# A change to a kernel

A Trainium2 kernel in raw Bass. Each change is traced through the code before it is run; then its result is given, and at the end why.

## The inputs

From the reference program:

~~~python
kernel_name = 'mk_flamingo_gated_d2_seqx_r8_8a2b3d'
~~~

The reference program's inputs, by name, type and shape:

~~~text
x: float32 [16, 64, 256]
ctx_1024: float32 [16, 64, 128]
mask_BxS2_bf1: bool [16, 64]
g_xattn: float32 [2]
g_ffn: float32 [2]
L0_xattn_Wq: float32 [256, 256]
L0_xattn_bq: float32 [256]
L0_xattn_Wk: float32 [128, 256]
L0_xattn_bk: float32 [256]
L0_xattn_Wv: float32 [128, 256]
L0_xattn_bv: float32 [256]
L0_xattn_Wkv_dca: float32 [128, 512]
L0_xattn_bkv_dca: float32 [512]
L0_xattn_qn_w: float32 [16]
L0_xattn_qn_b: float32 [16]
L0_xattn_kn_w: float32 [16]
L0_xattn_kn_b: float32 [16]
L0_xattn_kn_dca_w: float32 [16]
L0_xattn_kn_dca_b: float32 [16]
L0_xattn_Wo: float32 [256, 256]
L0_xattn_bo: float32 [256]
L0_ffn_gate_w: float32 [16, 256]
L0_ffn_Wg: float32 [16, 256, 64]
L0_ffn_Wu: float32 [16, 256, 64]
L0_ffn_Wd: float32 [16, 64, 256]
L0_ffn_sWg: float32 [256, 64]
L0_ffn_sWu: float32 [256, 64]
L0_ffn_sWd: float32 [64, 256]
L0_ffn_shared_gate_w: float32 [256, 1]
L1_xattn_Wq: float32 [256, 2048]
L1_xattn_Wk: float32 [128, 1024]
L1_xattn_Wv: float32 [128, 1024]
L1_xattn_Wo: float32 [2048, 256]
L1_ffn_lut: float32 [16]
L1_ffn_gate_idx: int32 [688, 256]
L1_ffn_up_idx: int32 [688, 256]
L1_ffn_down_idx: int32 [256, 688]
~~~

## The kernel

This version passes the check below. Parts that the changes do not touch are left out, as marked.

~~~python
from contextlib import ExitStack
import numpy as np
import concourse.bass as bass
from concourse import mybir
ALU = mybir.AluOpType
ACT = mybir.ActivationFunctionType
F32 = mybir.dt.float32
F32R = mybir.dt.float32r
BF16 = mybir.dt.bfloat16
I32 = mybir.dt.int32
U32 = mybir.dt.uint32
U8 = mybir.dt.uint8
AX = mybir.AxisListType.X
P = 128
B, S, D = 16, 64, 256
DV = 128
GROUPS = 4
TG = B * S // GROUPS
BG = TG // S
TILES = TG // P
# ... lines 21 to 26 left out
E, F, TOPK = 16, 64, 4
EC = E * F // P
NL = E + 2
H1, HD1, KV1 = 16, 128, 8
HALF = H1 // 2
PAIRS1 = HALF // 2
# ... lines 33 to 40 left out
MASKED = 1e30
NVEC = D + D
NVK = 2 * D
NCOL = 6
NWA = 2 * DC * D + 4 * D
NWC = DC * D + 2 * D
GB = 2 * DC * 4 * F + 2 * D
NWS = DC * 2 * F + D + DC * NL
GCW = HG * D + HG // 2 * 2 * DV + HG * D
NCONST = P + 2 + E
# ... lines 51 to 62 stand in the diff
    ctx = ExitStack()
    with ctx:
        def sb(name, shape, dt=F32):
            return ctx.enter_context(nc.sbuf_tensor(name, shape, dt))[:]
        def sem(name):
            return ctx.enter_context(nc.semaphore(name))
        def signals(phase, **per_group):
            return {k: Signal(sem(f"{phase}_{k}"), n) for k, n in per_group.items()}
        ps = ctx.enter_context(nc.psum_tensor("ps", [P, 8, 512], F32))[:]
        x = sb("x", [P, GROUPS * TILES, D])
        ctx_T = sb("ctx_T", [P, B * S])
        ctx_n = sb("ctx_n", [P, TILES, DV])
# ... lines 75 to 83 left out
        mask_rows = sb("mask_rows", [1, 2, TG], BF16)
# ... lines 85 to 92 left out
        xT_hi = sb("xT_hi", [P, DC, TG], F32R)
        xT_lo = sb("xT_lo", [P, DC, TG], F32R)
# ... lines 95 to 100 left out
        with nc.sbuf_tensor("workA", [P, 13248], F32) as early, \
                nc.sbuf_tensor("workAr", [P, 4 * TG + 2 * DC * TG], F32R) as early_r:
            workA, workAr = early[:], early_r[:]
        wM_hi = sb("wM_hi", [P, H1, D], F32R)
# ... lines 105 to 108 left out
        workr = sb("workr", [P, 8 * TG + NSEL], F32R)
# ... lines 110 to 148 left out
        waited = sem("waited")
        const_in, gates_in, x0_in, x_in, ctxT_in, vec_in, lut_in, mask_in = (
            sem(n) for n in ("const_in", "gates_in", "x0_in", "x_in", "ctxT_in", "vec_in", "lut_in", "mask_in"))
        wA1_in, wA2_in, wS_in, sel_in, setup_pool, setup_act, setup_dve, out_done = (
            sem(n) for n in ("wA1_in", "wA2_in", "wS_in", "sel_in", "setup_pool", "setup_act", "setup_dve", "out_done"))
        front = signals("front", stat=4, var_ready=1, rstd_ready=1, xn_ready=2, xT_done=1, hi_ready=1, lo_ready=1)
        A = signals("A", dve=4, act=1, ctx_hi=2, ctx_lo=2, kv_done=2, q_done=1, kv_ready=6, q_ready=1,
# ... lines 156 to 158 left out
                    o_done=1, o_biased=1, x_done=1, prep_hi=1, prep_lo=1)
        centred, wA_hi_ready, wA_lo_ready = sem("centred"), sem("wA_hi_ready"), sem("wA_lo_ready")
        A_prep_in = sem("A_prep_in")
        CH = EC + 1
        Bp = signals("B", dve=12, logits_done=1, shifted=1, exp_ready=1, gate_ready=1, comb_ready=2,
                     combT_done=1, combT_hi=1, combT_lo=1, gu_done=CH, tanh_ready=CH, h1=CH, h2=CH, bc_done=CH,
                     h3=CH, h_hi=CH, h_lo=CH, out_done=1, x_done=TILES, join_done=4, join_hi=4, join_lo=4)
        B_prep_in = sem("B_prep_in")
        C = signals("C", mask_ready=2, ctx_masked=TILES, cx_hi=1, cx_lo=1, q_done=2 * PAIRS1, q_ready=2 * PAIRS1,
                    scores_done=4, maxed=4, shifted=4, exp_ready=4, summed=4, recip_ready=4, probs_ready=4,
                    pT_done=4, pT_hi=4, pT_lo=4, z_done=2 * BG, z_hi=2 * BG, z_lo=2 * BG, out_done=2, x_done=2,
                    bits=4 * 3, level1=8 * 3, chosen=3 * 3, dec_hi=3, dec_lo=3)
# ... lines 171 to 176 stand in the diff
            for t in range(TILES):
                dve.wait_ge(*front["stat"].at(f, t + 1))
                dve.sem_inc(waited, 1)
                nc.vector.bn_aggr(mv[:, t, :], stats[:, t, :]).then_inc(*front["stat"].up())
            dve.wait_ge(*front["stat"].at(f, 4))
            nc.vector.tensor_scalar(ve, mv[:, :, 1], 1e-5, None, ALU.add).then_inc(*front["var_ready"].up())
        def front_norm(dve, f, g):
            dve.wait_ge(*front["rstd_ready"].at(f, 1))
            for t in range(TILES):
                nc.vector.tensor_scalar(xn[:, t, :], x[:, g * TILES + t, :], mv[:, t, 0:1], rstd[:, t:t + 1],
# ... lines 187 to 193 left out
        def turn(src, to):
            for c in range(DC):
                for t in range(TILES):
                    last = nc.tensor.transpose(ps[:, to, c * TG + t * P:c * TG + (t + 1) * P],
# ... lines 198 to 214 left out
        def mm3(out, l_hi, l_lo, r_hi, r_lo, start, stop, loose=False):
            for i, (l, r) in enumerate(((l_hi, r_hi), (l_hi, r_lo), (l_lo, r_hi))):
                last = nc.tensor.matmul(out, l, r, start=start and i == 0, stop=stop and i == 2)
            return last
# ... lines 219 to 231 left out
        kx = take(DC * BG * PAIRS0 * S).rearrange("p (k a n) -> p k a n", a=PAIRS0, n=S)
        qx = take(2 * DC * TG).rearrange("p (k h n) -> p k h n", h=2, n=S)
# ... lines 234 to 237 left out
        ctxm = [take_r(TG).rearrange("p (b n) -> p b n", b=BG) for _ in range(4)]
        aT_hi, aT_lo = (take_r(DC * TG).rearrange("p (c n) -> p c n", c=DC) for _ in range(2))
        def ctx_rows(g, lo, hi):
            return ctx_T[:, bass.ds(g * TG, TG)].rearrange("p (b n) -> p b n", b=BG)[:, :, lo:hi]
        def pe_A_kv(pe, n):
            pe.wait_ge(*A["ctx_hi"].at(n, 2))
            pe.wait_ge(*A["ctx_lo"].at(n, 2))
            for t in range(TILES):
                m = [c.rearrange("p b n -> p (b n)")[:, t * P:(t + 1) * P] for c in ctxm]
                mm3(ps[:, 4 + t, :], m[0], m[1], wkv_hi, wkv_lo, True, False)
                mm3(ps[:, 4 + t, :], m[2], m[3], wkvd_hi, wkvd_lo, False, True).then_inc(*A["kv_done"].up())
        def pe_A_q(pe, n):
            x_split(pe, n)
            for t in range(TILES):
                for c in range(DC):
                    last = mm3(ps[:, 6, t * D:(t + 1) * D], xT_hi[:, c, t * P:(t + 1) * P],
                               xT_lo[:, c, t * P:(t + 1) * P], wq_hi[:, c, :], wq_lo[:, c, :], c == 0, c == DC - 1)
            last.then_inc(*A["q_done"].up())
        def pe_A_turn(pe, n):
            pe.wait_ge(*A["scaled"].at(n, 1))
            for k in range(2):
                for c in range(DC):
                    for t in range(TILES):
                        last = nc.tensor.transpose(ps[:, 4 + k, c * TG + t * P:c * TG + (t + 1) * P],
                                                   qk4[:, t, k, c * P:(c + 1) * P], ident)
                last.then_inc(*A["qT_done"].up())
        def pe_A_scores(pe, n, t):
            pe.wait_ge(*A["kT_ready"].at(n, 2 * PAIRS0))
            pe.wait_ge(*A["qx_ready"].at(n, 2))
            for c in range(DC):
                o = ps[:, 2 * t + c, :].rearrange("p (a b n) -> p a b n", a=PAIRS0, b=2)
                for b in range(2):
                    k = c * BG + 2 * t + b
# ... lines 271 to 276 left out
        def act_A_square(act, n):
            act.wait_ge(*A["kv_ready"].at(n, 4))
            act.wait_ge(*A["q_ready"].at(n, 1))
# ... lines 280 to 304 left out
        def dve_A_q(dve, n):
            dve.wait_ge(*A["q_done"].at(n, 1))
            nc.vector.tensor_tensor(qk4[:, :, 0, :], ps[:, 6, :].rearrange("p (t n) -> p t n", t=TILES),
                                    bc_mid(bq, TILES), ALU.add).then_inc(*A["q_ready"].up())
# ... lines 309 to 358 left out
        def pe_A_out(pe, g):
            pe.wait_ge(*A["an_hi"].at(g, 1))
            pe.wait_ge(*A["an_lo"].at(g, 1))
            for t in range(TILES):
                for c in range(DC):
                    last = mm3(ps[:, 7, t * D:(t + 1) * D], aT_hi[:, c, t * P:(t + 1) * P],
# ... lines 365 to 409 left out
        def dve_A_add(dve, g):
# ... lines 411 to 415 left out
            nc.vector.scalar_tensor_tensor(out=xg, in0=an, scalar=tg[:, 0:1], in1=xg, op0=ALU.mult,
                                           op1=ALU.add).then_inc(*A["x_done"].up())
# ... lines 418 to 436 left out
        def pe_A(pe, g, more):
            n = g + 1
            if more:
                pe_A_kv(pe, n)
                pe_A_q(pe, n)
            pe_A_probs(pe, g, 0)
            if more:
                pe.wait_ge(*A["q_ready"].at(n, 1))
            pe_A_values(pe, g, 0)
            if more:
# ... lines 447 to 452 stand in the diff
                pe_A_scores(pe, n, 0)
            pe_A_turn_out(pe, g)
# ... lines 455 to 461 stand in the diff
            front_upper(act, 1, 7)
            act_A_square(act, 0)
            act_A_guess(act, 0)
            act.wait_ge(wS_in, 16)
            nc.scalar.copy(wS_hi, stage[:, GB:GB + NWS]).then_inc(setup_act, 1)
            act.wait_ge(sel_in, 16)
            nc.scalar.copy(sel.rearrange("p k n -> p (k n)"), stage[0:E + 1, 0:NSEL]).then_inc(setup_act, 1)
            act_A_qk(act, 0)
        def act_A(act, g, more):
# ... lines 471 to 474 left out
            act_A_exp(act, g, 0)
            if more:
                act_A_square(act, n)
                act_A_guess(act, n)
            act_A_exp(act, g, 1)
            act_A_probs(act, g, 0)
            if more:
                act_A_qk(act, n)
                front_upper(act, g + 2, 1)
# ... lines 484 to 490 stand in the diff
                    dve.wait_ge(*((wA1_in, 16), (vec_in, 16 * 6))[i])
                n = v.shape[1] // HD0
                h, mean = v.rearrange("p (h n) -> p h n", n=HD0), gsum[:, 0:n]
                nc.vector.tensor_reduce(mean, h, AX, ALU.add).then_inc(centred, 1)
                dve.wait_ge(centred, 3 * i + 1)
                nc.vector.tensor_scalar(mean, mean, 1.0 / HD0, None, ALU.mult).then_inc(centred, 1)
                dve.wait_ge(centred, 3 * i + 2)
                nc.vector.tensor_tensor(h, h, bc_last(mean, HD0), ALU.subtract).then_inc(centred, 1)
                dve.wait_ge(centred, 3 * i + 3)
# ... lines 500 to 532 left out
        def dve_A(dve, g, more):
# ... lines 534 to 553 left out
            if more:
                dve_A_values(dve, n)
            dve_A_add(dve, g)
            dve.wait_ge(*A["x_done"].at(g, 1))
        def pool_A_start(pool):
            front_pool(pool, 0)
            front_pool(pool, 1)
        def pool_A(pool, g, more):
            pool_A_prep(pool, g)
            pool_A_scale(pool, g, 0)
# ... lines 564 to 570 stand in the diff
            sp.sem_inc(waited, 1)
            sp.wait_ge(*A["prep_lo"].at(g, 1))
            sp.sem_inc(waited, 1)
        take = carver(work)
        lgs = take(TILES * NL).rearrange("p (t n) -> p t n", t=TILES)
        m8, ixf = (take(TILES * 8).rearrange("p (t n) -> p t n", t=TILES) for _ in range(2))
        ix = take(TILES * 8).bitcast(U32).rearrange("p (t n) -> p t n", t=TILES)
        ex, chosen, wsel = (take(TILES * E).rearrange("p (t n) -> p t n", t=TILES) for _ in range(3))
        comb = take(TILES * (E + 1)).rearrange("p (t n) -> p t n", t=TILES)
        eq = take(TILES * E * TOPK).rearrange("p (t n k) -> p t n k", t=TILES, k=TOPK)
        wsum, wrec, whalf, sgate = (take(TILES) for _ in range(4))
        th, h1, h2, h3 = ([take(TG) for _ in range(3)] for _ in range(4))
        take_r = carver(workr)
# ... lines 584 to 590 stand in the diff
        wvT = stage[:, HG * D + HG // 2 * DV:HG * D + HG * DV].rearrange("p (h n) -> p h n", h=HG // 2)
        wo1 = stage[:, HG * D + HG * DV:GCW].rearrange("p (h n) -> p h n", h=HG)
        JOIN = ((wM_hi, wM_lo), (wM_hi, wM_lo), (wN_hi, wN_lo), (wN_hi, wN_lo))
        def rows_B(k):
            return P if k < EC else F
        def gate_of(k):
            return ps[:, (3, 4, 1)[k % 3], 0:TG]
        def up_of(k):
            return ps[:, (3, 4, 1)[k % 3], TG:2 * TG]
        def up_B(k):
            return up_of(k) if k < EC else gate_of(k)[F:2 * F]
        def spread_of(k):
            return ps[:, (5, 2)[k % 2], 0:TG]
        def pe_B(pe, g):
            x_split(pe, 4 + g)
            for t in range(TILES):
                for c in range(DC):
                    last = mm3(logits[:, t * NL:(t + 1) * NL], xT_hi[:, c, t * P:(t + 1) * P],
# ... lines 609 to 616 stand in the diff
                        for c in range(DC):
                            last = mm3(o, w_hi[:, k // 2, c, col],
                                       w_lo[:, k // 2, c, col], xT_hi[:, c, :], xT_lo[:, c, :], c == 0, c == DC - 1)
                else:
                    for c in range(DC):
                        last = mm3(gate_of(k), sgu_hi[:, c, :], sgu_lo[:, c, :], xT_hi[:, c, :],
                                   xT_lo[:, c, :], c == 0, c == DC - 1)
                last.then_inc(*Bp["gu_done"].up())
            def spread(k):
                if k >= 2:
                    pe.wait_ge(*Bp["h3"].at(g, k - 1))
                o = spread_of(k)
                nc.tensor.matmul(o, sel[:, k, :], combT_hi, start=True, stop=False)
                nc.tensor.matmul(o, sel[:, k, :], combT_lo, start=False, stop=True).then_inc(*Bp["bc_done"].up())
            def down(k):
                pe.wait_ge(*Bp["h_hi"].at(g, k + 1))
                pe.wait_ge(*Bp["h_lo"].at(g, k + 1))
                n = rows_B(k)
                d_hi, d_lo = (ed_hi[:, k // 2, k % 2, :], ed_lo[:, k // 2, k % 2, :]) if k < EC else (sd_hi, sd_lo)
                for t in range(TILES):
                    last = mm3(ps[:, 6 + t, 0:D], h_hi[k % 3][0:n, t * P:(t + 1) * P],
                               h_lo[k % 3][0:n, t * P:(t + 1) * P], d_hi, d_lo, k == 0, k == EC)
                return last
# ... lines 640 to 645 stand in the diff
                    h = 2 * (r % 2) + i
                    for c in range(DC) if r < 2 else ():
                        last = nc.tensor.matmul(ps[:, 0, i * D + c * DV:i * D + (c + 1) * DV],
                                                wqT[:, h, c * P:(c + 1) * P], wkT[:, h // 2, :], start=True, stop=True)
                    if r >= 2:
                        last = nc.tensor.matmul(ps[:, 0, i * D:(i + 1) * D], wvT[:, h // 2, :],
                                                wo1[:, h, :], start=True, stop=True)
                last.then_inc(*Bp["join_done"].up())
            gate_up(0)
# ... lines 655 to 660 stand in the diff
            last.then_inc(*Bp["combT_done"].up())
            pe.wait_ge(*Bp["combT_hi"].at(g, 1))
            pe.wait_ge(*Bp["combT_lo"].at(g, 1))
            spread(0)
            spread(1)
            for k in range(3, EC + 1):
                gate_up(k)
                down(k - 3)
                spread(k - 1)
                if k in (3, 5, 7):
                    join(k // 2)
            down(EC - 2)
            spread(EC)
            pe.wait_ge(*Bp["join_lo"].at(g, 4))
# ... lines 675 to 681 stand in the diff
                n = rows_B(k)
                nc.scalar.activation(th[k % 3][0:n], gate_of(k)[0:n], ACT.Tanh,
                                     scale=0.5).then_inc(*Bp["tanh_ready"].up())
            def upper(k):
                act.wait_ge(*Bp["h3"].at(g, k + 1))
                n = rows_B(k)
                nc.scalar.copy(h_hi[k % 3][0:n], h3[k % 3][0:n]).then_inc(*Bp["h_hi"].up())
            def join(r):
                act.wait_ge(*Bp["join_done"].at(g, r + 1))
                w = JOIN[r][0][:, bass.ds(g * HG + 2 * (r % 2), 2), :]
# ... lines 692 to 697 left out
            join(0)
            tanh(2)
            act.wait_ge(*Bp["combT_done"].at(g, 1))
            nc.scalar.copy(combT_hi, combT).then_inc(*Bp["combT_hi"].up())
            upper(0)
            for k in range(3, EC + 1):
                tanh(k)
                upper(k - 2)
                if k in (3, 5, 7):
                    join(k // 2)
# ... lines 708 to 714 stand in the diff
                n = rows_B(k)
                dve.wait_ge(*Bp["tanh_ready"].at(g, k + 1))
                nc.vector.scalar_tensor_tensor(out=h1[k % 3][0:n], in0=th[k % 3][0:n], scalar=1.0,
                                               in1=gate_of(k)[0:n], op0=ALU.add,
                                               op1=ALU.mult).then_inc(*Bp["h1"].up())
                dve.wait_ge(*Bp["h1"].at(g, k + 1))
                nc.vector.tensor_tensor(h2[k % 3][0:n], h1[k % 3][0:n], up_B(k), ALU.mult).then_inc(*Bp["h2"].up())
            def weighted(k):
                n = rows_B(k)
                dve.wait_ge(*Bp["h2"].at(g, k + 1))
                dve.wait_ge(*Bp["bc_done"].at(g, k + 1))
                nc.vector.tensor_tensor(h3[k % 3][0:n], h2[k % 3][0:n], spread_of(k)[0:n],
                                        ALU.mult).then_inc(*Bp["h3"].up())
# ... lines 728 to 733 left out
            nc.vector.tensor_copy(lgs, logits.rearrange("p (t n) -> p t n", t=TILES)
                                  ).then_inc(*Bp["dve"].up())
            dve.wait_ge(*Bp["dve"].last(g))
            dve.sem_inc(waited, 1)
# ... lines 738 to 783 left out
            for t in range(TILES):
                xt = x[:, g * TILES + t, :]
                nc.vector.scalar_tensor_tensor(out=xt, in0=ps[:, 6 + t, 0:D], scalar=tg[:, 1:2], in1=xt,
                                               op0=ALU.mult, op1=ALU.add).then_inc(*Bp["x_done"].up())
            dve.wait_ge(*Bp["x_done"].at(g, TILES))
        def pool_B(pool, g):
            front_pool(pool, 5 + g)
            for k in range(EC + 1):
                n = rows_B(k)
# ... lines 793 to 799 stand in the diff
            sp.sem_inc(waited, 1)
            sp.wait_ge(*Bp["join_done"].at(g, 4))
            sp.sem_inc(waited, 1)
        take = carver(work)
        qt = take(PAIRS1 * 2 * TG).rearrange("p (j b h n) -> p j b h n", j=PAIRS1, b=BG, h=2)
        pC = take(2 * 512).rearrange("p (s k n) -> p s k n", s=2, k=8)
        mxC, smC, rcC = (take(4 * 8).rearrange("p (s n) -> p s n", s=4) for _ in range(3))
        bits = take(4 * RMAX).bitcast(I32).rearrange("p (b n) -> p b n", b=4)
        lev = take(8 * RMAX).rearrange("p (j n) -> p j n", j=8)
        take_r = carver(workr)
        pT_hi, pT_lo = (take_r(TILES * 512).rearrange("p (t n) -> p t n", t=TILES) for _ in range(2))
        cx_hi, cx_lo = (take_r(TILES * DV).rearrange("p (t n) -> p t n", t=TILES) for _ in range(2))
        z_hi, z_lo = (shared_r[:, i * HALF * TG:(i + 1) * HALF * TG].rearrange("p (h n) -> p h n", h=HALF)
# ... lines 813 to 818 stand in the diff
        ctx_g = stage[:, sum(ROUNDS):sum(ROUNDS) + TG]
        def decoded(w, g, r):
            if r < 2:
                return w[r][:, :, bass.ds(g * IG, IG)]
            return w[2][:, :, bass.ds(g * DG, DG)]
        def shape_r(v, r):
            return v.rearrange("p (c n) -> p c n", c=DC if r < 2 else FC)
        def pe_C(pe, g):
            x_split(pe, 8 + g)
            def queries(u):
                for j in range(PAIRS1):
                    n = u * PAIRS1 + j
                    if n >= 2:
                        pe.wait_ge(*C["q_ready"].at(g, n - 1))
# ... lines 833 to 839 stand in the diff
            def scores(u):
                if u == 0:
                    pe.wait_ge(*C["mask_ready"].at(g, 2))
                for s in range(2):
                    if u:
                        pe.wait_ge(*C["shifted"].at(g, s + 1))
                    nc.tensor.matmul(ps[:, 3 + s, :], ones_row, mask_rows.rearrange("p a n -> p (a n)"),
                                     start=True, stop=False)
                    pe.wait_ge(*C["q_ready"].at(g, u * PAIRS1 + 2 * s + 2))
                    for jj in range(2):
                        for b in range(BG):
                            k = jj * BG + b
# ... lines 852 to 855 left out
            def turn_probs(u, s):
                n = 2 * u + s
                pe.wait_ge(*C["probs_ready"].at(g, n + 1))
                if n >= 2:
                    pe.wait_ge(*C["pT_lo"].at(g, n - 1))
                for k in range(4):
                    last = nc.tensor.transpose(ps[:, TURNED[s], k * P:(k + 1) * P],
                                               pC[:, s, 2 * k:2 * k + 2, :].rearrange("p a b -> p (a b)"), ident)
                last.then_inc(*C["pT_done"].up())
            def mix(u):
                if u == 0:
                    pe.wait_ge(*C["cx_lo"].at(g, 1))
                    pe.wait_ge(*C["q_ready"].last(g))
                pe.wait_ge(*C["pT_lo"].at(g, 2 * u + 2))
                for t in range(TILES):
                    for b in range(2):
                        n = u * BG + 2 * t + b
                        if n >= 3:
                            pe.wait_ge(*C["z_lo"].at(g, n - 2))
                        r = slice(S * b, S * b + S)
                        mm3(z_of(n), cx_hi[r, t, :], cx_lo[r, t, :], pT_hi[r, t, :], pT_lo[r, t, :],
# ... lines 877 to 884 stand in the diff
                               z_lo[:, h, t * P:(t + 1) * P], wN_hi[:, hh, :], wN_lo[:, hh, :],
                               h == 0, h == HALF - 1)
                if t == TILES - 1:
                    last.then_inc(*C["out_done"].up())
            queries(0)
            scores(0)
            queries(1)
            turn_probs(0, 0)
            turn_probs(0, 1)
            scores(1)
            mix(0)
            output(0, 0)
            turn_probs(1, 0)
            turn_probs(1, 1)
            output(0, 1)
            front_pe(pe, 9 + g, 3)
# ... lines 901 to 907 stand in the diff
                    n = u * PAIRS1 + j
                    act.wait_ge(*C["q_done"].at(g, n + 1))
# ... lines 910 to 916 stand in the diff
                v = split_tokens(pC[:, s])
                nc.scalar.activation(v, v, ACT.Exp, scale=HD1 ** -0.5).then_inc(*C["exp_ready"].up())
            def upper_probs(u):
                for s in range(2):
                    act.wait_ge(*C["pT_done"].at(g, 2 * u + s + 1))
                    dst = pT_hi.rearrange("p t (j n) -> p t j n", j=PAIRS1)[:, :, 2 * s:2 * s + 2, :]
                    nc.scalar.copy(dst.rearrange("p t j n -> p j t n"),
                                   ps[:, TURNED[s], :].rearrange("p (j t n) -> p j t n", j=2, t=2)
                                   ).then_inc(*C["pT_hi"].up())
            def upper_z(u, k):
                act.wait_ge(*C["z_done"].at(g, u * BG + k + 1))
                if u and k == 0:
                    act.wait_ge(*C["out_done"].at(g, 1))
                nc.scalar.copy(z_hi[:, :, k * S:(k + 1) * S],
                               z_of(u * BG + k).rearrange("p (h n) -> p h n", h=HALF)).then_inc(*C["z_hi"].up())
# ... lines 932 to 941 left out
            act.wait_ge(*C["ctx_masked"].at(g, TILES))
            nc.scalar.copy(split_tokens(cx_hi), split_tokens(ctx_n)).then_inc(*C["cx_hi"].up())
            queries(0)
            level1(0)
            exps(0, 0)
            exps(0, 1)
            queries(1)
            upper_decoded(0)
            level1(1)
# ... lines 951 to 958 stand in the diff
            level1(2)
            upper_probs(1)
            front_upper(act, 9 + g, 3)
# ... lines 962 to 968 stand in the diff
                                    .broadcast_to([1, 2, TG]), -1.0, MASKED, ALU.add, ALU.mult
                                    ).then_inc(*C["mask_ready"].up())
            nc.vector.tensor_copy(ctx_g, ctx_T[:, bass.ds(g * TG, TG)]).then_inc(*C["mask_ready"].up())
            dve.wait_ge(C_nat_in, g * 16 + 16)
            for t in range(TILES):
                nc.vector.tensor_scalar(ctx_n[:, t, :], ctx_n[:, t, :], mask_n[:, bass.ds(g * TILES + t, 1)], None,
                                        ALU.mult).then_inc(*C["ctx_masked"].up())
            def shift(u, s):
                n = 2 * u + s
# ... lines 978 to 991 left out
            def lower_probs(u):
                for s in range(2):
                    dve.wait_ge(*C["pT_hi"].at(g, 2 * u + s + 1))
                    lo, hi = (v.rearrange("p t (j n) -> p t j n", j=PAIRS1)[:, :, 2 * s:2 * s + 2, :]
# ... lines 996 to 998 left out
            def lower_z(u, k):
                dve.wait_ge(*C["z_hi"].at(g, u * BG + k + 1))
                nc.vector.tensor_tensor(z_lo[:, :, k * S:(k + 1) * S],
                                        z_of(u * BG + k).rearrange("p (h n) -> p h n", h=HALF),
                                        z_hi[:, :, k * S:(k + 1) * S].bitcast(F32),
                                        ALU.subtract).then_inc(*C["z_lo"].up())
            def add(u):
                dve.wait_ge(*C["out_done"].at(g, u + 1))
                if u:
                    dve.wait_ge(*C["x_done"].at(g, 1))
                xg = x[:, bass.ds(g * TILES, TILES), :]
                nc.vector.scalar_tensor_tensor(out=xg, in0=ps[:, 2, :].rearrange("p (t n) -> p t n", t=TILES),
                                               scalar=tg[:, 2:3], in1=xg, op0=ALU.mult,
                                               op1=ALU.add).then_inc(*C["x_done"].up())
# ... lines 1013 to 1022 left out
            def choose(r):
                n = ROUNDS[r]
                dve.wait_ge(*C["level1"].at(g, 8 * r + 8))
                for i, step in enumerate((1, 2, 4)):
# ... lines 1027 to 1032 left out
                    dve.sem_inc(waited, 1)
                    nc.vector.copy_predicated(left, m, right).then_inc(*C["chosen"].up())
            take_bits(0)
            front_norm(dve, 9 + g, after(g))
            dve.wait_ge(*C["cx_hi"].at(g, 1))
            nc.vector.tensor_tensor(split_tokens(cx_lo), split_tokens(ctx_n), split_tokens(cx_hi).bitcast(F32),
                                    ALU.subtract).then_inc(*C["cx_lo"].up())
            shift(0, 0)
            shift(0, 1)
            sums(0, 0)
            sums(0, 1)
            choose(0)
            take_bits(1)
# ... lines 1046 to 1057 stand in the diff
            add(0)
            front_lower(dve, 9 + g, 3)
            for k in range(BG):
                lower_z(1, k)
            choose(2)
            add(1)
            dve.wait_ge(*C["x_done"].at(g, 2))
        def pool_C(pool, g):
            front_pool(pool, 9 + g)
            def scale(u):
# ... lines 1068 to 1072 left out
            def level1(r):
                n = ROUNDS[r]
                pool.wait_ge(*C["bits"].at(g, 4 * r + 1))
                if r:
                    pool.wait_ge(*C["dec_lo"].at(g, r))
                pool.sem_inc(waited, 1)
# ... lines 1079 to 1081 left out
            def lower(r):
                pool.wait_ge(*C["dec_hi"].at(g, r + 1))
                nc.gpsimd.tensor_tensor(decoded((fg_lo, fu_lo, fd_lo), g, r), shape_r(lev[:, 0, 0:ROUNDS[r]], r),
                                        decoded((fg_hi, fu_hi, fd_hi), g, r).bitcast(F32),
                                        ALU.subtract).then_inc(*C["dec_lo"].up())
            level1(0)
            scale(0)
            lower(0)
            level1(1)
            scale(1)
            lower(1)
# ... lines 1093 to 1099 stand in the diff
            sp.wait_ge(C_nat_in, g * 16 + 16)
            sp.sem_inc(waited, 1)
            sp.wait_ge(C_idx_in, g * 16 + 16)
            sp.sem_inc(waited, 1)
            sp.wait_ge(*C["cx_lo"].at(g, 1))
            sp.sem_inc(waited, 1)
            sp.wait_ge(*C["bits"].at(g, 4 * 3))
            sp.sem_inc(waited, 1)
        take = carver(work)
        fth, fh1, fh3 = ([take(TG) for _ in range(3)] for _ in range(3))
        take_r = carver(workr)
        fh_hi, fh_lo = ([take_r(TG) for _ in range(3)] for _ in range(2))
        def rows_D(k):
            return P if k < FC - 1 else FLAST
# ... lines 1114 to 1121 stand in the diff
                                   w_lo[:, c, k * P:(k + 1) * P], xT_hi[:, c, :], xT_lo[:, c, :], c == 0, c == DC - 1)
# ... lines 1123 to 1128 stand in the diff
                    last = mm3(ps[:, 6 + t, 0:D], fh_hi[k % 3][0:n, t * P:(t + 1) * P],
                               fh_lo[k % 3][0:n, t * P:(t + 1) * P], fd_hi[0:n, k, :], fd_lo[0:n, k, :],
                               k == 0, k == FC - 1)
                return last
            gate_up(0)
            gate_up(1)
            for k in range(2, FC):
                gate_up(k)
                down(k - 2)
            if more:
# ... lines 1139 to 1145 stand in the diff
                act.wait_ge(*Dp["gu_done"].at(g, k + 1))
                nc.scalar.activation(fth[k % 3][0:n], gate_of(k)[0:n], ACT.Tanh,
                                     scale=0.5).then_inc(*Dp["tanh_ready"].up())
            def upper(k):
                n = rows_D(k)
                act.wait_ge(*Dp["h3"].at(g, k + 1))
                nc.scalar.copy(fh_hi[k % 3][0:n], fh3[k % 3][0:n]).then_inc(*Dp["h_hi"].up())
            tanh(0)
            for k in range(1, FC):
                tanh(k)
                upper(k - 1)
# ... lines 1157 to 1163 stand in the diff
            for k in range(FC):
                n = rows_D(k)
                dve.wait_ge(*Dp["tanh_ready"].at(g, k + 1))
                nc.vector.scalar_tensor_tensor(out=fh1[k % 3][0:n], in0=fth[k % 3][0:n], scalar=1.0,
                                               in1=gate_of(k)[0:n], op0=ALU.add,
                                               op1=ALU.mult).then_inc(*Dp["h1"].up())
                dve.wait_ge(*Dp["h1"].at(g, k + 1))
                nc.vector.scalar_tensor_tensor(out=fh3[k % 3][0:n], in0=fh1[k % 3][0:n], scalar=0.5,
                                               in1=up_of(k)[0:n], op0=ALU.mult,
                                               op1=ALU.mult).then_inc(*Dp["h3"].up())
            if more:
                front_lower(dve, 13 + g, 0)
            dve.wait_ge(*Dp["out_done"].at(g, 1))
            for t in range(TILES):
                xt = x[:, g * TILES + t, :]
                nc.vector.scalar_tensor_tensor(out=xt, in0=ps[:, 6 + t, 0:D], scalar=tg[:, 3:4], in1=xt,
                                               op0=ALU.mult, op1=ALU.add).then_inc(*Dp["x_done"].up())
            dve.wait_ge(*Dp["x_done"].at(g, TILES))
        def pool_D(pool, g, more):
            if more:
                front_pool(pool, 13 + g)
            for k in range(FC):
                n = rows_D(k)
# ... lines 1187 to 1193 stand in the diff
                         x[:, bass.ds(g * TILES, TILES), :]).then_inc(out_done, 16)
        block = ctx.enter_context(nc.Block())
        @block.sync
        def _(sp):
            xr = a["x"].rearrange("t p n -> p t n")
            sp.dma_start(stage[:, 0:NWC], a["wA"][:, 0:NWC]).then_inc(wA1_in, 16)
            sp.dma_start(x[:, 0:TILES, :], xr[:, 0:TILES, :]).then_inc(x0_in, 16)
            sp.dma_start(stage[:, NWC:NWA], a["wA"][:, NWC:NWA]).then_inc(wA2_in, 16)
            sp.dma_start(const, a["const"]).then_inc(const_in, 16)
            sp.dma_start(ctx_T, a["ctx_T"]).then_inc(ctxT_in, 16)
# ... lines 1204 to 1224 left out
            with sp.Fori(0, GROUPS) as g:
                sp_D(sp, g)
            sp.wait_ge(out_done, 16 * GROUPS)
        @block.tensor
        def _(pe):
            pe.wait_ge(const_in, 16)
            pe.wait_ge(wA_lo_ready, 2)
            pe_A_start(pe)
            with pe.Fori(0, GROUPS - 1) as g:
                pe_A(pe, g, True)
# ... lines 1235 to 1245 stand in the diff
        @block.scalar
        def _(act):
            act.wait_ge(wA2_in, 16)
            nc.scalar.copy(wA_hi[:, NWC:], stage[:, NWC:NWA]).then_inc(wA_hi_ready, 1)
            act.wait_ge(centred, 6)
            nc.scalar.copy(wA_hi[:, 0:NWC], stage[:, 0:NWC]).then_inc(wA_hi_ready, 1)
            act.wait_ge(ctxT_in, 16)
            act.wait_ge(const_in, 16)
            act.wait_ge(setup_pool, 4)
            act_A_start(act)
            act.wait_ge(gates_in, 16)
            nc.scalar.activation(tg, gates, ACT.Tanh).then_inc(setup_act, 1)
# ... lines 1258 to 1273 stand in the diff
            dve_A(dve, GROUPS - 1, False)
            dve.wait_ge(const_in, 16)
            with dve.Fori(0, GROUPS) as g:
                dve_B(dve, g)
            pad = [w[:, :, INTER:FC * P].bitcast(F32) for w in (fg_hi, fg_lo, fu_hi, fu_lo)]
            for w in pad:
                nc.vector.memset(w, 0.0).then_inc(setup_dve, 1)
            with dve.Fori(0, GROUPS) as g:
                dve_C(dve, g)
            with dve.Fori(0, GROUPS - 1) as g:
                dve_D(dve, g, True)
            dve_D(dve, GROUPS - 1, False)
        @block.gpsimd
        def _(pool):
            nc.gpsimd.memset(expo, -0.5).then_inc(setup_pool, 1)
            nc.gpsimd.memset(workAr[:, 0:4 * TG].bitcast(F32), 0.0).then_inc(setup_pool, 1)
            nc.gpsimd.memset(kx.rearrange("p k a n -> p (k a n)"), 0.0).then_inc(setup_pool, 1)
            nc.gpsimd.memset(vz.rearrange("p t k b n -> p (t k b n)"), 0.0).then_inc(setup_pool, 1)
            pool.wait_ge(setup_pool, 4)
            pool_A_start(pool)
# ... lines 1294 to 1304 stand in the diff
        for name, phase, times in (("A", A, 2), ("B", Bp, 1), ("C", C, 1), ("D", Dp, 2)):
            for key, s in phase.items():
                assert s.n == times * s.per_group, (name, key, s.n, s.per_group)
def laid_out(i):
    f = {}
    f["x"] = i["x"].reshape(GROUPS * TILES, P, D)
    c = i["ctx_1024"].reshape(B * S, DV)
    f["ctx_T"] = c.T
    f["ctx_n"] = c.reshape(GROUPS * TILES, P, DV)
    def chunks(w):
# ... lines 1315 to 1318 left out
    wkv = np.stack([wkv.reshape(DV, 2, D), i["L0_xattn_Wkv_dca"].reshape(DV, 2, D)], axis=2).reshape(DV, -1)
# ... lines 1320 to 1337 left out
    k, v = (i[n].reshape(DV, GROUPS, HG // 2, HD1).transpose(1, 3, 2, 0).reshape(GROUPS, P, -1)
# ... lines 1339 to 1374 left out
~~~

## The check

Each version is built for the chip and then run in the instruction-level simulator with its race detector on. The run must end, and the outputs must be finite and agree with the reference within bounds. A version can fail by a data race, a semaphore race, a deadlock, NaN or inf, wrong values, a read of memory that it has not written, or a refusal by the build. The simulator fills memory that was never written with NaN and refuses most reads of bytes that still belong to an earlier tile.

## Change 1, to the kernel above

~~~diff
--- before.py
+++ after.py
@@ -51,12 +51,15 @@
 NSEL = (EC + 1) * P
 class Signal:
     def __init__(self, sem, per_group):
-        self.sem, self.per_group, self.n = sem, per_group, 0
+        self.sem, self.per_group, self.n, self.base = sem, per_group, 0, 0
+    def start_at(self, base):
+        self.base = base
+        return self.sem, base
     def up(self):
         self.n += 1
         return self.sem, 1
     def at(self, g, n):
-        return self.sem, g * self.per_group + n
+        return self.sem, g * self.per_group + (n + self.base)
     def last(self, g):
         return self.at(g, self.n)
 def build(nc, a):
@@ -171,6 +174,8 @@
         C_nat_in, C_idx_in = sem("C_nat_in"), sem("C_idx_in")
         Dp = signals("D", gu_done=FC, tanh_ready=FC, h1=FC, h3=FC, h_hi=FC, h_lo=FC, out_done=1,
                      x_done=TILES)
+        free_at_start = [s.start_at(n) for s, n in ((A["x_done"], 1), (Bp["x_done"], 1), (C["x_done"], 1),
+                                                    (Dp["x_done"], 1), (Bp["h2"], 3), (Dp["h3"], 3))]
         def front_stats(dve, f, g):
             for t in range(TILES):
                 nc.vector.bn_stats(stats[:, t, :], x[:, g * TILES + t, :]).then_inc(*front["stat"].up())
@@ -447,6 +452,7 @@
                 pe_A_turn(pe, n)
                 front_pe(pe, g + 2, 1)
             pe_A_probs(pe, g, 1)
+            pe.wait_ge(*A["x_done"].at(g, 0))
             pe_A_values(pe, g, 1)
             if more:
                 pe.wait_ge(*front["lo_ready"].at(g + 2, 1))
@@ -455,7 +461,6 @@
             if more:
                 pe_A_scores(pe, n, 1)
             pe_A_out(pe, g)
-            pe.wait_ge(*A["x_done"].at(g, 1))
         def act_A_start(act):
             act_A_ctx(act, 0)
             front_upper(act, 0, 7)
@@ -484,7 +489,6 @@
             act_A_probs(act, g, 1)
             act_A_an(act, g)
             act_A_upper(act, g)
-            act.wait_ge(*A["x_done"].at(g, 1))
         def dve_A_start(dve):
             for i, v in enumerate((stage[:, 0:NWC], bq, bkv[:, 0:D])):
                 if i < 2:
@@ -564,7 +568,6 @@
             if more:
                 front_pool(pool, g + 2)
             pool_A_scale(pool, g, 1)
-            pool.wait_ge(*A["x_done"].at(g, 1))
         def sp_A(sp, g):
             sp.dma_start(stage[:, 0:GB], a["wB"][bass.ds(g, 1)].rearrange("o p n -> p (o n)")).then_inc(A_prep_in, 16)
             sp.wait_ge(A_prep_in, g * 16 + 16)
@@ -584,7 +587,7 @@
         h_hi, h_lo = ([take_r(TG) for _ in range(3)] for _ in range(2))
         combT_hi, combT_lo = (take_r(TG)[0:E + 1] for _ in range(2))
         sel = take_r((EC + 1) * P)[0:E + 1].rearrange("p (k n) -> p k n", k=EC + 1)
-        logits = ps[:, 7, TG:TG + TILES * NL]
+        logits = ps[:, 0, 0:TILES * NL]
         combT = ps[0:E + 1, 6, TG:2 * TG]
         wqT, wkT = stage[:, 0:HG * D].rearrange("p (h n) -> p h n", h=HG), \
             stage[:, HG * D:HG * D + HG // 2 * DV].rearrange("p (h n) -> p h n", h=HG // 2)
@@ -609,8 +612,7 @@
                                xT_lo[:, c, t * P:(t + 1) * P], wr_hi[:, c, :], wr_lo[:, c, :], c == 0, c == DC - 1)
             last.then_inc(*Bp["logits_done"].up())
             def gate_up(k):
-                if k >= 3:
-                    pe.wait_ge(*Bp["h2"].at(g, k - 2))
+                pe.wait_ge(*Bp["h2"].at(g, k - 2))
                 if k < EC:
                     col = slice(k % 2 * P, k % 2 * P + P)
                     for o, w_hi, w_lo in ((gate_of(k), eg_hi, eg_lo), (up_of(k), eu_hi, eu_lo)):
@@ -640,6 +642,7 @@
             def join(r):
                 if r == 0:
                     pe.wait_ge(B_prep_in, g * 16 + 16)
+                    pe.wait_ge(*Bp["dve"].at(g, 1))
                 if r:
                     pe.wait_ge(*Bp["join_lo"].at(g, r))
                 for i in range(2):
@@ -655,6 +658,7 @@
             gate_up(1)
             join(0)
             gate_up(2)
+            pe.wait_ge(*Bp["x_done"].at(g, 0))
             pe.wait_ge(*Bp["comb_ready"].at(g, 2))
             for t in range(TILES):
                 last = nc.tensor.transpose(combT[:, t * P:(t + 1) * P], comb[:, t, :], ident)
@@ -675,7 +679,6 @@
             front_pe(pe, 5 + g, 0)
             down(EC - 1)
             down(EC).then_inc(*Bp["out_done"].up())
-            pe.wait_ge(*Bp["x_done"].at(g, TILES))
         def act_B(act, g):
             def tanh(k):
                 act.wait_ge(*Bp["gu_done"].at(g, k + 1))
@@ -708,7 +711,6 @@
             upper(EC - 1)
             front_upper(act, 5 + g, 0)
             upper(EC)
-            act.wait_ge(*Bp["x_done"].at(g, TILES))
         def dve_B(dve, g):
             front_stats(dve, 5 + g, after(g))
             def gated(k):
@@ -793,7 +795,6 @@
                 pool.wait_ge(*Bp["h_hi"].at(g, k + 1))
                 nc.gpsimd.tensor_tensor(h_lo[k % 3][0:n], h3[k % 3][0:n], h_hi[k % 3][0:n].bitcast(F32),
                                         ALU.subtract).then_inc(*Bp["h_lo"].up())
-            pool.wait_ge(*Bp["x_done"].at(g, TILES))
         def sp_B(sp, g):
             sp.dma_start(stage, a["wC"][bass.ds(g, 1)].rearrange("o p n -> p (o n)")).then_inc(B_prep_in, 16)
             sp.wait_ge(B_prep_in, g * 16 + 16)
@@ -813,6 +814,8 @@
                       for i in range(2))
         idx = stage[:, 0:sum(ROUNDS)].bitcast(I32)
         TURNED = (5, 0)
+        def q_of(n):
+            return ps[:, (1, 7)[n % 2], :]
         POOL_LEVEL1 = 5
         def z_of(n):
             return ps[:, (6, 7, 1)[n % 3], :]
@@ -833,7 +836,7 @@
                     for h in range(2):
                         hh = 2 * n + h
                         for c in range(DC):
-                            last = mm3(ps[:, 1 + n % 2, h * TG:(h + 1) * TG], wM_hi[:, hh, c * DV:(c + 1) * DV],
+                            last = mm3(q_of(n)[:, h * TG:(h + 1) * TG], wM_hi[:, hh, c * DV:(c + 1) * DV],
                                        wM_lo[:, hh, c * DV:(c + 1) * DV], xT_hi[:, c, :], xT_lo[:, c, :],
                                        c == 0, c == DC - 1)
                     last.then_inc(*C["q_done"].up())
@@ -877,8 +880,8 @@
                             True, True).then_inc(*C["z_done"].up())
             def output(u, t):
                 pe.wait_ge(*C["z_lo"].at(g, u * BG + 2 * t + 2))
-                if u and t == 0:
-                    pe.wait_ge(*C["x_done"].at(g, 1))
+                if t == 0:
+                    pe.wait_ge(*C["x_done"].at(g, u))
                 for h in range(HALF):
                     hh = u * HALF + h
                     last = mm3(ps[:, 2, t * D:(t + 1) * D], z_hi[:, h, t * P:(t + 1) * P],
@@ -901,7 +904,6 @@
             mix(1)
             output(1, 0)
             output(1, 1)
-            pe.wait_ge(*C["x_done"].at(g, 2))
         def act_C(act, g):
             def queries(u):
                 for j in range(PAIRS1):
@@ -910,7 +912,7 @@
                     if u:
                         act.wait_ge(*C["scores_done"].at(g, j // 2 + 1))
                     nc.scalar.copy(qt[:, j].rearrange("p b h n -> p h b n"),
-                                   ps[:, 1 + n % 2, :].rearrange("p (h b n) -> p h b n", h=2, b=BG)
+                                   q_of(n).rearrange("p (h b n) -> p h b n", h=2, b=BG)
                                    ).then_inc(*C["q_ready"].up())
             def exps(u, s):
                 act.wait_ge(*C["shifted"].at(g, 2 * u + s + 1))
@@ -951,8 +953,8 @@
             upper_probs(0)
             exps(1, 0)
             upper_z(0, 0)
+            exps(1, 1)
             upper_z(0, 1)
-            exps(1, 1)
             upper_z(0, 2)
             upper_z(0, 3)
             upper_decoded(1)
@@ -962,7 +964,6 @@
             for k in range(BG):
                 upper_z(1, k)
             upper_decoded(2)
-            act.wait_ge(*C["x_done"].at(g, 2))
         def dve_C(dve, g):
             front_stats(dve, 9 + g, after(g))
             nc.vector.tensor_scalar(mask_rows, mask_row8[:, bass.ds(g * TG, TG)].unsqueeze(1)
@@ -1046,12 +1047,10 @@
             lower_probs(0)
             shift(1, 0)
             shift(1, 1)
-            lower_z(0, 0)
-            lower_z(0, 1)
             sums(1, 0)
-            lower_z(0, 2)
             sums(1, 1)
-            lower_z(0, 3)
+            for k in range(BG):
+                lower_z(0, k)
             choose(1)
             take_bits(2)
             lower_probs(1)
@@ -1093,7 +1092,6 @@
             level1(2)
             lower(2)
             pool.wait_ge(*C["dec_lo"].at(g, 3))
-            pool.wait_ge(*C["x_done"].at(g, 2))
         def sp_C(sp, g):
             sp.dma_start(ctx_n, a["ctx_n"][bass.ds(g * TILES, TILES)].rearrange("t p n -> p t n")).then_inc(C_nat_in, 16)
             sp.dma_start(idx, a["idx"][bass.ds(g, 1)].rearrange("o p n -> p (o n)")).then_inc(C_idx_in, 16)
@@ -1114,8 +1112,7 @@
         def pe_D(pe, g, more):
             x_split(pe, 12 + g)
             def gate_up(k):
-                if k >= 3:
-                    pe.wait_ge(*Dp["h3"].at(g, k - 2))
+                pe.wait_ge(*Dp["h3"].at(g, k - 2))
                 for o, w_hi, w_lo in ((gate_of(k), fg_hi, fg_lo), (up_of(k), fu_hi, fu_lo)):
                     for c in range(DC):
                         last = mm3(o, w_hi[:, c, k * P:(k + 1) * P],
@@ -1123,6 +1120,8 @@
                 last.then_inc(*Dp["gu_done"].up())
             def down(k):
                 n = rows_D(k)
+                if k == 0:
+                    pe.wait_ge(*Dp["x_done"].at(g, 0))
                 pe.wait_ge(*Dp["h_hi"].at(g, k + 1))
                 pe.wait_ge(*Dp["h_lo"].at(g, k + 1))
                 for t in range(TILES):
@@ -1139,7 +1138,6 @@
                 front_pe(pe, 13 + g, 0)
             down(FC - 2)
             down(FC - 1).then_inc(*Dp["out_done"].up())
-            pe.wait_ge(*Dp["x_done"].at(g, TILES))
         def act_D(act, g, more):
             def tanh(k):
                 n = rows_D(k)
@@ -1157,7 +1155,6 @@
             upper(FC - 1)
             if more:
                 front_upper(act, 13 + g, 0)
-            act.wait_ge(*Dp["x_done"].at(g, TILES))
         def dve_D(dve, g, more):
             if more:
                 front_dve(dve, 13 + g, g + 1)
@@ -1187,7 +1184,6 @@
                 pool.wait_ge(*Dp["h_hi"].at(g, k + 1))
                 nc.gpsimd.tensor_tensor(fh_lo[k % 3][0:n], fh3[k % 3][0:n], fh_hi[k % 3][0:n].bitcast(F32),
                                         ALU.subtract).then_inc(*Dp["h_lo"].up())
-            pool.wait_ge(*Dp["x_done"].at(g, TILES))
         def sp_D(sp, g):
             sp.wait_ge(*Dp["x_done"].at(g, TILES))
             sp.dma_start(a["out"][bass.ds(g * TILES, TILES)].rearrange("t p n -> p t n"),
@@ -1235,11 +1231,14 @@
             pe_A(pe, GROUPS - 1, False)
             pe.wait_ge(setup_dve, 6)
             pe.wait_ge(setup_act, 2)
+            pe.wait_ge(*A["x_done"].last(GROUPS - 1))
             with pe.Fori(0, GROUPS) as g:
                 pe_B(pe, g)
+            pe.wait_ge(*Bp["x_done"].last(GROUPS - 1))
             with pe.Fori(0, GROUPS) as g:
                 pe_C(pe, g)
             pe.wait_ge(*C["dec_lo"].last(GROUPS - 1))
+            pe.wait_ge(*C["x_done"].last(GROUPS - 1))
             with pe.Fori(0, GROUPS - 1) as g:
                 pe_D(pe, g, True)
             pe_D(pe, GROUPS - 1, False)
@@ -1258,16 +1257,21 @@
             with act.Fori(0, GROUPS - 1) as g:
                 act_A(act, g, True)
             act_A(act, GROUPS - 1, False)
+            act.wait_ge(*A["x_done"].last(GROUPS - 1))
             with act.Fori(0, GROUPS) as g:
                 act_B(act, g)
             act.wait_ge(setup_dve, 6)
+            act.wait_ge(*Bp["x_done"].last(GROUPS - 1))
             with act.Fori(0, GROUPS) as g:
                 act_C(act, g)
+            act.wait_ge(*C["x_done"].last(GROUPS - 1))
             with act.Fori(0, GROUPS - 1) as g:
                 act_D(act, g, True)
             act_D(act, GROUPS - 1, False)
         @block.vector
         def _(dve):
+            for signal, n in free_at_start:
+                dve.sem_inc(signal, n)
             dve_A_start(dve)
             with dve.Fori(0, GROUPS - 1) as g:
                 dve_A(dve, g, True)
@@ -1294,11 +1298,14 @@
             with pool.Fori(0, GROUPS - 1) as g:
                 pool_A(pool, g, True)
             pool_A(pool, GROUPS - 1, False)
+            pool.wait_ge(*A["x_done"].last(GROUPS - 1))
             with pool.Fori(0, GROUPS) as g:
                 pool_B(pool, g)
             pool.wait_ge(setup_dve, 6)
+            pool.wait_ge(*Bp["x_done"].last(GROUPS - 1))
             with pool.Fori(0, GROUPS) as g:
                 pool_C(pool, g)
+            pool.wait_ge(*C["x_done"].last(GROUPS - 1))
             with pool.Fori(0, GROUPS - 1) as g:
                 pool_D(pool, g, True)
             pool_D(pool, GROUPS - 1, False)
~~~

### Trace

1. Hunks in order.
 - `Signal` gains `base`; `at` adds it, and `last` still returns `self.at(g, self.n)`.
 - `free_at_start` gives base 1 to the four `x_done` signals and base 3 to `Bp["h2"]` and `Dp["h3"]`.
 - Phase A: PE waits `x_done.at(g, 0)` before `pe_A_values(pe, g, 1)`; the end-of-group waits of PE, ACT and Pool go.
 - Phase B: `logits` moves from bank 7 to bank 0; `gate_up` always waits `h2.at(g, k - 2)`; `join(0)` waits `dve.at(g, 1)`; PE waits `x_done.at(g, 0)` before `combT`; three end waits go.
 - Phase C: `q_of` uses banks 1 and 7; `output` waits `x_done.at(g, u)`; `exps(1, 1)` and `lower_z(0, k)` move; end waits go.
 - Phase D: `gate_up` always waits `h3.at(g, k - 2)`; `down(0)` waits `x_done.at(g, 0)`; end waits go.
 - Blocks: PE, ACT and Pool get `x_done.last(GROUPS - 1)` between phases; DVE starts with `dve.sem_inc(signal, n)`.

2. Do the starting increments reach the right semaphores? `start_at` returns `self.sem, base`, and the vector block loops `for signal, n in free_at_start`, so A, B, C and D `x_done` start at 1, `h2` and `h3` at 3. Every later increment of these six also comes from DVE. Group 0, k = 0 of `gate_up` waits h2 >= 0 - 2 + 3 = 1, met by the start value. This closes.

3. Is the B ring right across a group boundary? EC = 16 * 64 / 128 = 8, CH = 9, and 9 % 3 = 0. For g = 1, k = 0 the wait is 9 - 2 + 3 = 10, so seven real increments: h2 of chunk 6, the last user of bank 3. k = 1 needs 11, chunk 7 in bank 4. k = 2 needs 12, chunk 8 in bank 1. A middle trip, g = 1, k = 5, needs 15, which is chunk 2 of the same group, bank 1. The last, k = 8, needs 18, chunk 5 in bank 1. The ring closes.

4. Does ACT overwrite `th[0]` or `h_hi[0]` early at that boundary? `tanh(0)` waits `gu_done`, behind h2 of chunk 6, which follows h1's read of `th[0]`. `upper(0)` waits h3, which waits `bc_done` of `spread(0)`, a matmul behind the previous `down(6)` on PE. The Trainium skill's TensorE page states that MATMULs complete in program order, so the read of `h_hi[0]` has ended.

5. Do the logits in bank 0 meet another user? They are written after `x_split`, whose waits cover the readers of the previous bank-0 turn as far as the printed calls show (its body is left out). 2 * 18 = 36 columns fit. `join(0)`, the next writer of bank 0, waits `dve.at(g, 1)`, the increment attached to the printed copy into `lgs` if nothing in the omitted lines precedes it. The copy uses `.last(g)` right after its own `up()`, so the value depends on how many calls of `up()` have been traced.

6. That makes `last` the next question: what is `self.n` where the new lines call `last`? `n` grows by one for each traced `up()`, not per execution. The closing check `assert s.n == times * s.per_group` stands inside the `with ctx:` body, before the block's context exits, so the decorated functions have been traced at once, in file order: sync, tensor, scalar, vector, gpsimd. The same assert has `("A", A, 2)`: phase A is traced twice, in the `Fori` body and in the tail call.

7. PE and ACT are traced before vector, so `A["x_done"].n` is 0 there. `last(3)` = 3 * 1 + 0 + 1 = 4. Four means the start value plus groups 0 to 2; the last group's add is not covered. For B, 3 * 2 + 0 + 1 = 7 against a full 9; C is also 7 against 9. These waits are weaker than their look, though reachable.

8. Does weakness alone give a race before anything else? In the first B group, `comb_ready` and the `lgs` copy come from DVE after its A add, so `combT`, `join(0)` and the reuse of `wM` stand behind that add. `tanh(0)` writes `th[0]` in `work`, with only `gu_done` and the weak wait ahead. Whether `an` shares those bytes depends on carver lines that are left out; no finding can rest on them.

9. The gpsimd block is traced after vector. What is its value? `dve_A_add` holds one `up()` on `A["x_done"]`, and `x_done=1` is its per-group count. `dve_A` is traced once in `dve.Fori(0, GROUPS - 1)` and once in the tail, so n = 2, as the assert demands. `pool.wait_ge(*A["x_done"].last(GROUPS - 1))` therefore waits for 3 * 1 + (2 + 1) = 6.

10. What does the semaphore reach? Start 1, then three executions in the loop and one in the tail: 1 + 3 + 1 = 5. No other line increments it; in particular `sem_inc` names `waited` elsewhere. Pool waits for 6 and stays there.

11. What follows from that stop? `pool_B` never runs, so `Bp["h_lo"]` stays 0. PE stops in `down(0)` at `h_lo.at(0, 1)`, reached in the loop trip k = 3. ACT and DVE then stop on later `gu_done` and `bc_done`, and SP on signals of later groups. If the front step in `pool_B` is needed sooner, the stop is only earlier. The earlier A phase does not depend on Pool passing this line.

12. Remaining places briefly. For Pool, B is traced once, so `Bp["x_done"].last(3)` = 6 + 2 + 1 = 9, exactly the full count, and C likewise. Only phase A, traced twice, overshoots. In C, `q_of` on bank 7 for odd n meets `z_of` on 7 only after `q_ready.last(g)` in `mix`, which in PE's trace is also computed with n = 0; the z writes there follow `probs_ready` chains instead, and z n = 1 is behind `scores(1)`, which waits `q_ready` 8. That order closes.

13. Weighing: the Pool wait for 6 on a semaphore that ends at 5 holds on every schedule. A race through the weak PE and ACT waits for 4 is possible only with an unseen overlap. The forecast is a hang at the start of phase B.

Verdict before the run: it deadlocks (chance of passing: 3 in 100).

### Result

The version deadlocked.

~~~text
DeadlockException: Deadlock detected!
simulate(): machine quiescent with 24 timeline(s) still parked — deadlock:
  core 0 I-116: parked on SemWait { wait: SyncWait { sync_type: semaphore, id: 181, ant_name: Some("B_join_done"), wait_mode: sem_ge_reg, wait_value: None, wait_reg: Some("SP_tmp_113") }, receive_overhead_ns: 0 }
  core 0 I-1600: parked on SemWait { wait: SyncWait { sync_type: semaphore, id: 176, ant_name: Some("B_h3"), wait_mode: sem_ge_reg, wait_value: None, wait_reg: Some("Activation_tmp_1571") }, receive_overhead_ns: 8 }
  core 0 I-2358: parked on SemWait { wait: SyncWait { sync_type: semaphore, id: 119, ant_name: Some("front_rstd_ready"), wait_mode: sem_ge_reg, wait_value: None, wait_reg: Some("DVE_tmp_2355") }, receive_overhead_ns: 7 }
  core 0 I-2946: parked on SemWait { wait: SyncWait { sync_type: semaphore, id: 155, ant_name: Some("A_x_done"), wait_mode: sem_ge_imm, wait_value: Some(6), wait_reg: None }, receive_overhead_ns: 8 }
  core 0 I-574: parked on SemWait { wait: SyncWait { sync_type: semaphore, id: 178, ant_name: Some("B_h_lo"), wait_mode: sem_ge_reg, wait_value: None, wait_reg: Some("PE_tmp_480") }, receive_overhead_ns: 29 }
[cut]
~~~

## Trying a fix

Steps 9 and 10 found this: I-2946 is Pool's `A["x_done"].last(GROUPS - 1)`, immediate 6, against 5 reachable. A repair needs counts independent of tracing. Step 7's weak PE and ACT waits, and PE's `last` on `q_ready` and `dec_lo`, get the full counts too.

~~~diff
--- before.py
+++ after.py
@@ -869,5 +869,5 @@
                 if u == 0:
                     pe.wait_ge(*C["cx_lo"].at(g, 1))
-                    pe.wait_ge(*C["q_ready"].last(g))
+                    pe.wait_ge(*C["q_ready"].at(g, 2 * PAIRS1))
                 pe.wait_ge(*C["pT_lo"].at(g, 2 * u + 2))
                 for t in range(TILES):
@@ -1232,12 +1232,12 @@
             pe.wait_ge(setup_dve, 6)
             pe.wait_ge(setup_act, 2)
-            pe.wait_ge(*A["x_done"].last(GROUPS - 1))
+            pe.wait_ge(*A["x_done"].at(GROUPS - 1, 1))
             with pe.Fori(0, GROUPS) as g:
                 pe_B(pe, g)
-            pe.wait_ge(*Bp["x_done"].last(GROUPS - 1))
+            pe.wait_ge(*Bp["x_done"].at(GROUPS - 1, TILES))
             with pe.Fori(0, GROUPS) as g:
                 pe_C(pe, g)
-            pe.wait_ge(*C["dec_lo"].last(GROUPS - 1))
-            pe.wait_ge(*C["x_done"].last(GROUPS - 1))
+            pe.wait_ge(*C["dec_lo"].at(GROUPS - 1, 3))
+            pe.wait_ge(*C["x_done"].at(GROUPS - 1, 2))
             with pe.Fori(0, GROUPS - 1) as g:
                 pe_D(pe, g, True)
@@ -1258,12 +1258,12 @@
                 act_A(act, g, True)
             act_A(act, GROUPS - 1, False)
-            act.wait_ge(*A["x_done"].last(GROUPS - 1))
+            act.wait_ge(*A["x_done"].at(GROUPS - 1, 1))
             with act.Fori(0, GROUPS) as g:
                 act_B(act, g)
             act.wait_ge(setup_dve, 6)
-            act.wait_ge(*Bp["x_done"].last(GROUPS - 1))
+            act.wait_ge(*Bp["x_done"].at(GROUPS - 1, TILES))
             with act.Fori(0, GROUPS) as g:
                 act_C(act, g)
-            act.wait_ge(*C["x_done"].last(GROUPS - 1))
+            act.wait_ge(*C["x_done"].at(GROUPS - 1, 2))
             with act.Fori(0, GROUPS - 1) as g:
                 act_D(act, g, True)
@@ -1299,12 +1299,12 @@
                 pool_A(pool, g, True)
             pool_A(pool, GROUPS - 1, False)
-            pool.wait_ge(*A["x_done"].last(GROUPS - 1))
+            pool.wait_ge(*A["x_done"].at(GROUPS - 1, 1))
             with pool.Fori(0, GROUPS) as g:
                 pool_B(pool, g)
             pool.wait_ge(setup_dve, 6)
-            pool.wait_ge(*Bp["x_done"].last(GROUPS - 1))
+            pool.wait_ge(*Bp["x_done"].at(GROUPS - 1, TILES))
             with pool.Fori(0, GROUPS) as g:
                 pool_C(pool, g)
-            pool.wait_ge(*C["x_done"].last(GROUPS - 1))
+            pool.wait_ge(*C["x_done"].at(GROUPS - 1, 2))
             with pool.Fori(0, GROUPS - 1) as g:
                 pool_D(pool, g, True)
~~~

The phase waits become 5, 9 and 9 on PE, ACT and Pool, each the exact end value with its base. `q_ready` needs 8 per group, already awaited by `scores(1)`, and `dec_lo` ends at 12, so both are reachable. No added wait depends on a later instruction of the engine that holds it. The remaining risk is a race between groups that the deadlock hid, in left-out lines of A or C, where the end-of-group waits went. The printed rings close, so passing is likelier than not. Chance of passing: 77 in 100.

The patched version passed the check.

The diff takes the `x_done` phase targets off the tracing order, and with them the run ends and passes; the patched version was not run on a chip. It cures the fault and keeps the overlap between groups that the change made. The fuller counts on PE and ACT, and those of `q_ready` and `dec_lo`, were not tested alone. `Bp["dve"].last(g)` in `dve_B` still takes its target from the traced count. The forecast's "The printed rings close" also rests on `FC`, a left-out number, for the D ring.

## Why change 1 failed

The code decides this: `last` returns `self.at(g, self.n)`, and `n` counts traced `up()` calls, so a body traced twice counts twice. Before the change Pool ended each group on `A["x_done"].at(g, 1)`, a count written out at the line. A chip would hang too: the Trainium skill's page on debugging hangs names unsatisfiable semaphore waits as a cause; not run there.

The trace in hindsight. The forecast was right, by the true cause; steps 9 and 10 decided it, and step 6 supplied the double tracing.
 - Step 11 is false in part: "ACT and DVE then stop on later `gu_done` and `bc_done`, and SP on signals of later groups". The message shows ACT on `B_h3`, DVE on `front_rstd_ready` and SP on `B_join_done`. PE stops in `down(0)` of group 0, after `join(0)` alone, so SP's missing value is group 0's 4.

The result bears on step 11's doubt: DVE stops at a front step, likely for want of the front step in `pool_B`, whose link to it is left out. Steps 5 and 8 rested partly on left-out lines. The weak PE and ACT waits of step 7 (4 and 7) are gone in the patched version, which waits for 5 and 9.

To carry over. When a wait target is read from a counter that grows as code is traced, compute it at that line, with the engine blocks already traced and the number of times each body was traced, and compare it both with the count that the wait is meant to cover and with the count that the semaphore can reach at run time.
